# A change to a kernel

A Trainium2 kernel in raw Bass. Each change is traced through the code before it is run; then its result is given, and at the end why.

## The inputs

From the reference program:

~~~python
kernel_name = 'mk_decoder_postln_d1_seqx_r4_29a81e'
~~~

The reference program's inputs, by name, type and shape:

~~~text
x: float32 [2, 512, 1024]
pos_BxS: int32 [2, 512]
ctx_1024: float32 [2, 1024, 256]
L0_attn_Wq: float32 [1024, 1024]
L0_attn_bq: float32 [1024]
L0_attn_Wk: float32 [1024, 1024]
L0_attn_bk: float32 [1024]
L0_attn_Wv: float32 [1024, 1024]
L0_attn_bv: float32 [1024]
L0_attn_Wo: float32 [1024, 1024]
L0_attn_bo: float32 [1024]
L0_xattn_attn_read_w: float32 [256, 3, 4]
L0_xattn_attn_read_g: float32 [768]
L0_xattn_attn_read_b: float32 [768]
L0_xattn_qkv_w: float32 [3, 256, 256]
L0_xattn_attn_wod_w: float32 [264, 256]
L0_xattn_attn_wab_w: float32 [112, 256]
L0_xattn_attn_wab_b: float32 [112]
L0_xattn_attn_du_w: float32 [256, 8]
L0_xattn_attn_du_b: float32 [256]
L0_xattn_mlp_read_w: float32 [256, 2, 4]
L0_xattn_mlp_read_g: float32 [512]
L0_xattn_mlp_read_b: float32 [512]
L0_xattn_mlp_wod_w: float32 [264, 1024]
L0_xattn_mlp_wab_w: float32 [112, 1024]
L0_xattn_mlp_wab_b: float32 [112]
L0_xattn_mlp_du_w: float32 [256, 8]
L0_xattn_mlp_du_b: float32 [256]
L0_ffn_w_gate: int32 [2752, 1024]
L0_ffn_s_gate: float32 [2752]
L0_ffn_w_up: int32 [2752, 1024]
L0_ffn_s_up: float32 [2752]
L0_ffn_w_down: int32 [1024, 2752]
L0_ffn_s_down: float32 [1024]
~~~

## The kernel

This version passes the check below. Parts that the changes do not touch are left out, as marked.

~~~python
from contextlib import ExitStack
import numpy as np
import concourse.bass as bass
from concourse import mybir
F32 = mybir.dt.float32
F32R = mybir.dt.float32r
BF16 = mybir.dt.bfloat16
I32 = mybir.dt.int32
ALU = mybir.AluOpType
ACT = mybir.ActivationFunctionType
AX_X = mybir.AxisListType.X
P = 128
TOK = 1024
SEQ = 512
D = 1024
KC = D // P
NT = TOK // P
# ... lines 18 to 24 left out
HID = 256
# ... lines 26 to 29 left out
DR = 8
# ... lines 31 to 38 left out
class Chain:
    def __init__(self, eng, sem, per_turn):
        self.eng, self.sem, self.per_turn, self.start, self.n = eng, sem, per_turn, 0, 0
    def turn(self, i):
        self.start, self.n = i * self.per_turn, 0
    def __call__(self, ins):
        self.n += 1
        ins.then_inc(self.sem, 1)
        self.eng.wait_ge(self.sem, self.start + self.n)
    def full(self):
        assert self.n == self.per_turn, f"{self.n} instructions in a turn, {self.per_turn} said"
# ... lines 50 to 76 left out
    A.T = ps(f"{tag}_T", [P, 2, QB, P], F32)
# ... lines 78 to 106 left out
    def turn(h):
        _, qb, _ = step_of(h)
        pe.wait_ge(A.probs_ready, g * HALVES + h + 1)
        for j2 in range(2):
            m = 2 * h + j2
            if m >= 2:
                s = lifted_by_scalar(m - 2)
                pe.wait_ge(A.lifted_s if s else A.lifted_v,
                           g * (LIFTS_S if s else LIFTS_V) + lifts_until(m - 2, s))
            for kc in range(qb + 1):
                last = pe.transpose(A.T[:, m % 2, kc, :],
                                    A.probs[:, h % P_RING, j2, kc * P:(kc + 1) * P], ident[:, :])
            last.then_inc(A.turned, 1)
# ... lines 120 to 130 left out
        for kc in range(qb + 1):
# ... lines 132 to 173 left out
def attention_vector(dve, A, g, scale, chain, out_hi, out_lo):
    for s in range(HALVES + PV_LAG + 1):
# ... lines 176 to 194 left out
        if A.split_out and s > PV_LAG and (s - PV_LAG - 1) % 2:
            u = (s - PV_LAG - 1) // 2
            dve.wait_ge(A.out_hi, g * UNITS + u + 1)
            at = slice(u * P, (u + 1) * P)
            dve.tensor_tensor(out_lo[:, at], A.O[u % 2][:, 0:P], out_hi[:, at].bitcast(F32),
                              ALU.subtract).then_inc(A.out_lo, 1)
# ... lines 201 to 206 left out
        last = pool.tensor_tensor(p, p, A.inverse[:, h % P_RING, j2:j2 + 1].broadcast_to((P, n)), ALU.mult)
    last.then_inc(A.probs_ready, 1)
def constants(nc, sb, sem):
    C = Constants()
    C.ident = sb("ident", [P, P], F32)
    C.ident_bf = sb("ident_bf", [P, P], BF16)
    C.mask = sb("mask", [P, P], BF16)
    C.half = sb("minus_half", [P, 4], F32)
    C.eps = sb("eps", [P, 4], F32)
    made = sem("constants_made")
    with nc.Block() as block:
        @block.gpsimd
        def _(pool):
            pool.memset(C.ident[:, :], 0.0).then_inc(made, 1)
            pool.memset(C.ident_bf[:, :], 0.0).then_inc(made, 1)
            pool.memset(C.mask[:, :], 0.0).then_inc(made, 1)
            pool.memset(C.half[:, :], -0.5).then_inc(made, 1)
# ... lines 224 to 232 left out
def self_attention(nc, mem, sem, C, X, scratch):
    scale = (D // 32) ** -0.5
    with ExitStack() as ctx:
        sb, ps = mem(ctx)
# ... lines 237 to 243 left out
        Q = Heads(qh=sb("qh", [P, TOK], F32R), ql=sb("ql", [P, TOK], F32R),
# ... lines 245 to 251 left out
        x_loaded = [sem(f"x_loaded{r}") for r in range(2)]
# ... lines 253 to 258 left out
        dve_order, waits_met = sem("sa_dve_order"), sem("sa_pool_waits_met")
        with nc.Block() as block:
            @block.sync
            def _(sp):
                for m in range(3):
                    sp.dma_start(wraw[:, m, 0:D + 1], X["wqkv"][0, m]).then_inc(w_loaded[m], 16)
                for c in range(KC):
                    if c >= 2:
                        sp.wait_ge(x_lo, c - 1)
                    sp.dma_start(xraw[:, c % 2, :], X["xT"][:, c, :]).then_inc(x_loaded[c % 2], 16)
                def group(g, last):
                    if not last:
                        for m in range(3):
                            sp.wait_ge(w_split, 3 * g + m + 1)
                            sp.dma_start(wraw[:, m, 0:D + 1], X["wqkv"][g + 1, m]).then_inc(w_loaded[m], 16)
                    sp.wait_ge(A.out_hi, UNITS * (g + 1))
                    sp.dma_start(scratch["o_hi"][g], oh[:, :].bitcast(F32)).then_inc(stored_hi, 16)
                    sp.wait_ge(A.out_lo, UNITS * (g + 1))
                    sp.dma_start(scratch["o_lo"][g], ol[:, :].bitcast(F32)).then_inc(stored_lo, 16)
# ... lines 278 to 283 left out
            def _(pool):
                def split(m, g):
                    pool.wait_ge(w_loaded[m], 16 * (g + 1))
                    stand(pool, waits_met)
# ... lines 288 to 291 left out
                    pool.tensor_tensor(wl[:, m], raw, wh[:, m].bitcast(F32), ALU.subtract).then_inc(w_split, 1)
# ... lines 293 to 303 left out
            def _(pe):
                pe.wait_ge(x_lo, KC)
                with pe.Fori(0, SELF_GROUPS) as g:
                    for m in range(3):
                        pe.wait_ge(w_split, 3 * g + m + 1)
                        for half in range(2):
                            r = 2 * m + half
                            at = slice(half * SEQ, (half + 1) * SEQ)
# ... lines 312 to 314 left out
                            terms = [(w, x, c) for c in range(KC) for w, x in ((wh, xh), (wl, xh), (wh, xl))]
# ... lines 316 to 331 left out
            def _(act):
                for c in range(KC):
                    act.wait_ge(x_loaded[c % 2], 16 * (c // 2 + 1))
                    act.copy(xh[:, c, :], xraw[:, c % 2, :]).then_inc(x_hi, 1)
                with act.Fori(0, SELF_GROUPS) as g:
                    for r in range(6):
                        m, half = r // 2, r % 2
                        at = slice(half * SEQ, (half + 1) * SEQ)
                        dst = (Q.qh, Q.kh, vt)[m]
# ... lines 341 to 346 left out
            def _(dve):
                for c in range(KC):
                    dve.wait_ge(x_hi, c + 1)
                    dve.tensor_tensor(xl[:, c, :], xraw[:, c % 2, :], xh[:, c, :].bitcast(F32),
                                      ALU.subtract).then_inc(x_lo, 1)
                chain = Chain(dve, dve_order, HALVES)
                with dve.Fori(0, SELF_GROUPS) as g:
                    chain.turn(g)
                    for r in range(4):
                        m, half = r // 2, r % 2
                        at = slice(half * SEQ, (half + 1) * SEQ)
                        hi, lo = ((Q.qh, Q.ql), (Q.kh, Q.kl))[m]
                        dve.wait_ge(proj_hi, 6 * g + r + 1)
                        dve.scalar_tensor_tensor(lo[:, at], banks[r % 2][:, :], bias[:, m:m + 1],
                                                 hi[:, at].bitcast(F32), ALU.add,
                                                 ALU.subtract).then_inc(proj_lo, 1)
                    for r in range(2):
                        dve.wait_ge(v_turned, 2 * g + r + 1)
                        dve.tensor_copy(Q.v[:, 4 * r:4 * r + 4, :], A.T[:, r]).then_inc(v_ready, 1)
                    attention_vector(dve, A, g, scale, chain, oh, ol)
                    chain.full()
                    dve.wait_ge(stored_lo, 16 * (g + 1))
def rope_tables(nc, sb, sem, ctx_sb, X):
    nf = 8
    inv = (np.float32(1.0) / np.float32(10000.0) ** (np.arange(nf, dtype=np.float32) / np.float32(nf))).astype(np.float32)
    turn_parts = (6.28125, 0.0019350051879882812, 3.0199157e-07)
    magic = 12582912.0
    cos, sin = sb("cos", [P, NT, nf], F32), sb("sin", [P, NT, nf], F32)
    pos_i, pos = ctx_sb("pos_i", [P, NT], I32), ctx_sb("pos", [P, NT], F32)
    ang, k = ctx_sb("ang", [P, NT, nf], F32), ctx_sb("k", [P, NT, nf], F32)
    loaded, order, reduced, done = sem("pos_loaded"), sem("rope_order"), sem("rope_reduced"), sem("rope_done")
    with nc.Block() as block:
        @block.sync
        def _(sp):
            sp.dma_start(pos_i[:, :], X["pos"]).then_inc(loaded, 16)
        @block.vector
        def _(dve):
            chain = Chain(dve, order, 0)
            dve.wait_ge(loaded, 16)
            chain(dve.tensor_copy(pos[:, :], pos_i[:, :]))
            for f in range(nf):
                chain(dve.tensor_scalar(ang[:, :, f], pos[:, :], float(inv[f]), None, ALU.mult))
            for table, quarter in ((cos, 0.25), (sin, 0.0)):
                chain(dve.tensor_scalar(k[:, :, :], ang[:, :, :], float(1 / (2 * np.pi)), quarter, ALU.mult, ALU.add))
                chain(dve.tensor_scalar(k[:, :, :], k[:, :, :], magic, None, ALU.add))
                chain(dve.tensor_scalar(k[:, :, :], k[:, :, :], magic, None, ALU.subtract))
                src = ang
                for part in turn_parts:
                    chain(dve.scalar_tensor_tensor(table[:, :, :], k[:, :, :], -part, src[:, :, :], ALU.mult, ALU.add))
                    src = table
                chain(dve.tensor_scalar(table[:, :, :], table[:, :, :], float(2 * np.pi) * quarter, None, ALU.add))
                chain(dve.tensor_scalar(table[:, :, :], table[:, :, :], 3.1415925, -3.1415925, ALU.min, ALU.max))
            dve.sem_inc(reduced, 1)
        @block.scalar
        def _(act):
            act.wait_ge(reduced, 1)
            for t in (cos, sin):
                act.activation(t[:, :, :], t[:, :, :], ACT.Sin).then_inc(done, 1)
            act.wait_ge(done, 2)
    return cos, sin
# ... lines 407 to 417 stand in the diff
        bo = sb("bo", [P, D], F32)
        def two(name, shape, dt):
            return [sb(f"{name}{j}", shape, dt) for j in range(2)]
        oh_t, ol_t = two("oh_t", [P, KC, P], F32R), two("ol_t", [P, KC, P], F32R)
        x_t, x1 = two("x_t", [P, D], F32), two("x1", [P, D], F32)
        xt_t = two("xt_t", [P, KC, P], F32)
        yn, ynt = two("yn", [P, 3 * HID], F32), two("ynt", [P, 6, P], F32)
        qk_pad, v_pad = two("qk_pad", [P, 32, 32], F32), two("v_pad", [P, 16, 32], F32)
        qk_hi, qk_lo = two("qk_hi", [P, 8, P], F32R), two("qk_lo", [P, 8, P], F32R)
        rot = sb("rot", [P, 32, 2, 8], F32)
        rot_cross = sb("rot_cross", [P, 32, 2, 8], F32)
        stats, mv = two("stats", [P, 2, 6], F32), two("mv", [P, 2], F32)
        stats3, mv3 = two("stats3", [P, 3, 6], F32), two("mv3", [P, 2, 3], F32)
        rstd, rstd3 = two("rstd", [P, 1], F32), two("rstd3", [P, 3], F32)
# ... lines 432 to 664 stand in the diff
        slots = [Heads(qh=sb(f"xqh{s}", [P, TOK], F32R), ql=sb(f"xql{s}", [P, TOK], F32R),
                                 kh=sb(f"xkh{s}", [P, TOK], F32R), kl=sb(f"xkl{s}", [P, TOK], F32R),
                                 v=sb(f"xv{s}", [P, NT, P], F32)) for s in range(2)]
        out = sb("y_t", [P, TOK], F32)
        A = attention_buffers(sb, ps, sem, "xa", False)
        loaded = [sem(f"xqkv_loaded{s}") for s in range(2)]
        stored, dve_order = sem("y_stored"), sem("xa_dve_order")
        with nc.Block() as block:
            @block.sync
            def _(sp):
                def load(i, s):
                    g, q = 2 * i + s, slots[s]
                    for dst, src, c in ((q.qh, scratch["qk_hi"], g), (q.ql, scratch["qk_lo"], g),
                                        (q.kh, scratch["qk_hi"], g + 4), (q.kl, scratch["qk_lo"], g + 4)):
                        sp.dma_start(dst[:, :].bitcast(F32), src[c]).then_inc(loaded[s], 16)
                    sp.dma_start(q.v[:, :, :], scratch["v"].rearrange("t p n -> p t n")[:, :, bass.ds(g * P, P)]
                                 ).then_inc(loaded[s], 16)
                def turn(i, last):
                    for s in range(2):
                        g = 2 * i + s
                        sp.wait_ge(A.out_hi, UNITS * (g + 1))
                        sp.dma_start(scratch["y"][g], out[:, :]).then_inc(stored, 16)
                        if not last:
                            load(i + 1, s)
                for s in range(2):
                    load(0, s)
                with sp.Fori(0, X_GROUPS // 2 - 1) as i:
                    turn(i, False)
                turn(X_GROUPS // 2 - 1, True)
                sp.wait_ge(stored, 16 * X_GROUPS)
            @block.tensor
            def _(pe):
                with pe.Fori(0, X_GROUPS // 2) as i:
                    for s in range(2):
                        g = 2 * i + s
                        pe.wait_ge(loaded[s], 80 * (i + 1))
                        attention_tensor(pe, A, slots[s], C.ident, C.mask, C.ident_bf, g)
# ... lines 702 to 723 left out
def cross_write(nc, mem, sem, C, X, scratch):
# ... lines 725 to 728 left out
    with ExitStack() as ctx:
        sb, ps = mem(ctx)
# ... lines 731 to 734 left out
        read_w = sb("read_w2", [P, KC, 64], F32)
        gamma, beta = sb("gamma2", [P, 2 * HID], F32), sb("beta2", [P, 2 * HID], F32)
# ... lines 737 to 739 left out
        y_t, x1, low = some(G, "y_tile", [P, 4, P]), some(G, "x1_tile", [P, D]), some(G, "low", [DR + 1, P])
# ... lines 741 to 749 left out
        yn, ynt = some(G, "yn2", [P, 2 * HID]), some(G, "ynt2", [P, 4, P])
        silu = some(2, "silu", [P, HID])
        stats, mv = some(G, "stats_w", [P, 2, 6]), some(G, "mv_w", [P, 2])
        stats2, mv2 = some(G, "stats_r", [P, 2, 6]), some(G, "mv_r", [P, 2, 2])
        rstd, rstd2 = some(G, "rstd_w", [P, 1]), some(G, "rstd_r", [P, 2])
        T = ps("T4", [P, KC, P], F32)
# ... lines 756 to 767 left out
        E = {n: sem(f"w_{n}") for n in names}
        x2_stored = sem("x2_stored")
        dve_order, pool_order, act_order = sem("w_dve_order"), sem("w_pool_order"), sem("w_act_order")
        waits_met = sem("w_dve_waits_met")
# ... lines 772 to 775 left out
        with nc.Block() as block:
            @block.sync
            def _(sp):
                def load_y(i, j):
                    sp.dma_start(y_t[j][:, :, :], scratch["y"].rearrange("g p t -> p g t")[
                        :, :, bass.ds((G * i + j) * P, P)]).then_inc(y_loaded[j], 16)
                def load_x1(i, j):
                    sp.dma_start(x1[j][:, :], scratch["x1"][G * i + j]).then_inc(x1_loaded[j], 16)
                def turn(i, last):
                    if not last:
                        for j in range(G):
                            sp.wait_ge(F[0]["w_done"], G * i + j + 1)
                            load_y(i + 1, j)
                    for j in range(G):
                        if not last:
                            sp.wait_ge(E["resid_ready"], G * i + j + 1)
                            load_x1(i + 1, j)
                        sp.wait_ge(E["x2_ready"], G * i + j + 1)
                        sp.dma_start(scratch["x2"][G * i + j], h[j][:, :]).then_inc(x2_stored, 16)
                load_y(0, 0)
                for dst, src in ((wod[0][:, :, :], X["wod"][0]), (wlow[0][:, :, :], X["wlow"][0]),
                                 (wab_b[0][:, :], X["wab_b"][0]), (du[0][:, :], X["du"][0])):
                    sp.dma_start(dst, src).then_inc(first_loaded, 16)
# ... lines 799 to 802 left out
                for dst, src in ((read_w[:, :, :], X["read2"]), (gamma[:, :], X["g2"]), (beta[:, :], X["b2"]),
# ... lines 804 to 806 left out
                    sp.dma_start(dst, src).then_inc(rest_loaded, 16)
# ... lines 808 to 810 left out
                sp.wait_ge(x2_stored, 16 * NT)
            @block.tensor
            def _(pe):
# ... lines 814 to 841 left out
                def read(i, j):
                    pe.wait_ge(E["h_lifted"], G * i + j + 1)
                    if j >= 2:
                        pe.wait_ge(E["yn_normed"], G * i + j - 1)
# ... lines 846 to 848 left out
                    last.then_inc(E["read_done"], 1)
                pe.wait_ge(first_loaded, 16 * 4)
                pe.wait_ge(ones_made, G)
                with pe.Fori(0, TURNS) as i:
# ... lines 853 to 864 left out
                    for j in range(G):
                        pe.wait_ge(E["yn_ready"], G * i + j + 1)
                        if j:
                            pe.wait_ge(E["yn_lifted"], G * i + j)
# ... lines 869 to 872 left out
                        for q in range(4):
# ... lines 874 to 876 left out
                            for gu in range(2):
                                for m in range(2):
                                    for kc in range(2):
                                        at = (2 * q + m) * P
# ... lines 881 to 1085 left out
        sb, ps = mem(ctx)
# ... lines 1087 to 1106 left out
        acc_zero, ones_made, waits_met = sem("acc_zero"), sem("ffn_ones_made"), sem("ffn_pe_waits_met")
# ... lines 1108 to 1186 left out
                def turn(i, last):
                    for s in range(2):
                        present = whether_lower(i, s)
                        pe.wait_ge(w_lo, 6 * i + 2 * s + 2)
                        if s == 0:
                            pe.wait_ge(total_read, 3 * i + 1)
                        chosen(present, lambda lower: gate_up_half(i, s, 0, lower))
                        if s == 0:
                            pe.wait_ge(added, NT * i + 1)
                        total_of(i, s + 1)
                        chosen(present, lambda lower: gate_up_half(i, s, 1, lower))
                    present = whether_lower(i, 2)
                    pe.wait_ge(total_read, 3 * (i + 1))
                    chosen(present, lambda lower: [down(i, t, lower) for t in range(4)])
                    if not last:
                        pe.wait_ge(h_ready, 4 * (i + 1))
                        total_of(i + 1, 0)
                    chosen(present, lambda lower: [down(i, t, lower) for t in range(4, NT)])
# ... lines 1205 to 1224 left out
                def turn(i, last):
                    for n in (2, 3):
                        upper(i, n)
                    for n in range(4):
                        s, th = n // 2, n % 2
                        if th == 0:
                            act.wait_ge(s_loaded[s], 16 * (i + 1))
                        act.wait_ge(gu_done, 4 * i + n + 1)
                        act.activation(gate[:, n % 2, :], G[th][:, :], ACT.Silu,
                                       scale=scales[:, s, 0:1]).then_inc(gate_ready, 1)
                        act.wait_ge(h_ready, 4 * i + n + 1)
                        act.copy(hh[:, s, th * SEQ:(th + 1) * SEQ], hf[:, n % 2, :]).then_inc(h_hi, 1)
                        if n == 0:
                            for k in (4, 5):
                                upper(i, k)
                        if n == 2 and not last:
                            for k in (0, 1):
                                upper(i + 1, k)
# ... lines 1243 to 1289 left out
                def turn(i, last):
                    for n in (2, 3):
                        split(i, n)
                    for n in range(4):
                        gated(i, n)
                        if n in (0, 2):
                            read_total(i, 1 + n // 2)
                        gated_lower(i, n)
                        if n == 0:
                            for k in (4, 5):
                                split(i, k)
                        if n == 2 and not last:
                            for k in (0, 1):
                                split(i + 1, k)
                    for t in range(NT):
                        add(i, t)
                        if not last and t == 4:
                            read_total(i + 1, 0)
# ... lines 1308 to 1323 left out
        sb, _ = mem(ctx)
# ... lines 1325 to 1328 left out
        stats, mv = [sb(f"stats_f{j}", [P, 2, 6], F32) for j in range(2)], [sb(f"mv_f{j}", [P, 2], F32) for j in range(2)]
        rstd = [sb(f"rstd_f{j}", [P, 1], F32) for j in range(2)]
        scale_loaded = sem("s_down_loaded")
        x2_loaded = [sem(f"x2_loaded{j}") for j in range(2)]
        scaled, resid, stats_ready, rstd_ready, o_ready, stored = (
            sem(f"f_{n}") for n in ("scaled", "resid", "stats_ready", "rstd_ready", "o_ready", "stored"))
        dve_order, pool_order, waits_met = sem("f_dve_order"), sem("f_pool_order"), sem("f_dve_waits_met")
# ... lines 1336 to 1341 left out
                def turn(i, last):
                    for j in range(2):
                        if not last:
                            sp.wait_ge(resid, 2 * i + j + 1)
                            sp.dma_start(x2[j][:, :], scratch["x2"][2 * i + 2 + j]).then_inc(x2_loaded[j], 16)
                    for j in range(2):
                        sp.wait_ge(o_ready, 2 * i + j + 1)
                        sp.dma_start(out[2 * i + j], o[j][:, :]).then_inc(stored, 16)
# ... lines 1350 to 1388 left out
    scratch = {
        n: nc.dram_tensor(f"scratch_{n}", shape, F32, kind="Internal").ap() for n, shape in (
            ("o_hi", (SELF_GROUPS, P, TOK)), ("o_lo", (SELF_GROUPS, P, TOK)), ("x1", (NT, P, D)),
            ("qk_hi", (8, P, TOK)), ("qk_lo", (8, P, TOK)), ("v", (NT, P, 512)),
            ("y", (X_GROUPS, P, TOK)), ("x2", (NT, P, D)))}
# ... lines 1394 to 1398 left out
        def sem(name):
            taken.append(nc.alloc_semaphore(name=name))
            return taken[-1]
# ... lines 1402 to 1406 left out
        sb, _ = mem(outer)
        C = constants(nc, sb, sem)
# ... lines 1409 to 1466 left out
def kernel(**inputs):
# ... lines 1468 to 1471 left out
    aps = {k: nc.dram_tensor(f"in_{k}", v.shape, mybir.dt.from_np(v.dtype), kind="ExternalInput").ap()
           for k, v in arrays.items()}
    X = dict(aps)
# ... lines 1475 to 1480 left out
~~~

## The check

Each version is built for the chip and then run in the instruction-level simulator with its race detector on. The run must end, and the outputs must be finite and agree with the reference within bounds. A version can fail by a data race, a semaphore race, a deadlock, NaN or inf, wrong values, a read of memory that it has not written, or a refusal by the build. The simulator fills memory that was never written with NaN and refuses most reads of bytes that still belong to an earlier tile.

## Change 1, to the kernel above

~~~diff
--- before.py
+++ after.py
@@ -407,11 +407,21 @@
 def rstd_of(pool, C, out, var, n, order, done):
     order(pool.tensor_tensor(out, var, C.eps[:, 0:n], ALU.add))
     pool.tensor_tensor(out, out, C.half[:, 0:n], ALU.pow).then_inc(done, 1)
+def pipeline(eng, step):
+    LAGS = 3
+    for s in range(LAGS):
+        step(s, s, lambda lag: lag <= s)
+    with eng.Fori(0, (NT - LAGS) // 2) as i:
+        for k in range(2):
+            step(2 * i + LAGS + k, LAGS + k, lambda lag: True)
+    for s in range(LAGS + (NT - LAGS) // 2 * 2, NT + LAGS):
+        step(s, s, lambda lag: 0 <= s - lag < NT)
 def cross_read(nc, mem, sem, C, X, scratch, cos, sin):
     with ExitStack() as ctx:
         sb, ps = mem(ctx)
+        RAW = 3
         woh, wol = sb("woh", [P, KC, D], F32R), sb("wol", [P, KC, D], F32R)
-        woraw = sb("woraw", [P, 2, D], F32)
+        woraw = sb("woraw", [P, RAW, D], F32)
         read_w = sb("read_w", [P, KC, 96], F32)
         qkv_w = sb("qkv_w", [P, 2, 3, HID], F32)
         gamma, beta = sb("gamma", [P, 3 * HID], F32), sb("beta", [P, 3 * HID], F32)
@@ -432,233 +442,251 @@
         Wo, T = ps("Wo", [P, D], F32), ps("T2", [P, KC, P], F32)
         R, QKV = ps("R", [P, 2, SEQ], F32), ps("QKV", [P, 2, SEQ], F32)
         R4 = R[:, :, 0:384].rearrange("p a (c o h) -> p a c o h", c=4, o=3)
-        wo_loaded = [sem(f"wo_loaded{r}") for r in range(2)]
+        wo_loaded = [sem(f"wo_loaded{r}") for r in range(RAW)]
         wo_hi, wo_lo, weights_loaded = sem("wo_hi"), sem("wo_lo"), sem("read_weights_loaded")
         padded = sem("pads_zeroed")
         o_loaded = [sem(f"o_loaded{j}") for j in range(2)]
         x_loaded = [sem(f"x_tile_loaded{j}") for j in range(2)]
         names = ("wo_done", "xb_ready", "stats_ready", "rstd_ready", "x1_ready", "x1_turned", "x1_lifted",
                  "read_done", "stats3_ready", "rstd3_ready", "yn_scaled", "yn_ready", "yn_turned", "yn_lifted",
-                 "qkv_done", "v_copied", "rotated", "qk_turned", "qk_hi_ready", "qk_lo_ready", "resid_done",
+                 "qkv_done", "v_copied", "rotated", "qk_turned", "qk_hi_ready", "resid_done",
                  "yn_normed")
         E = {n: sem(f"r_{n}") for n in names}
-        x1_stored, v_stored, qk_stored = sem("x1_stored"), sem("v_stored"), sem("qk_stored")
-        dve_order, pool_order, waits_met = sem("r_dve_order"), sem("r_pool_order"), sem("r_dve_waits_met")
+        qk_lo_ready = sem("r_qk_lo_ready")
+        v_stored, qk_stored, x1_stored = ([sem(f"{n}_stored{j}") for j in range(2)] for n in ("v", "qk", "x1"))
+        crossed, gathered, gathered3 = sem("r_crossed"), sem("r_gathered"), sem("r_gathered3")
+        pool_order, pool_order3, waits_met = sem("r_pool_order"), sem("r_pool_order3"), sem("r_dve_waits_met")
         with nc.Block() as block:
             @block.sync
             def _(sp):
-                for n, (dst, src) in enumerate(((read_w[:, :, :], X["read1"]), (qkv_w[:, :, :, :], X["qkv_w"]),
-                                                (gamma[:, :], X["g1"]), (beta[:, :], X["b1"]), (bo[:, :], X["bo"]))):
-                    sp.dma_start(dst, src).then_inc(weights_loaded, 16)
-                for c in range(KC):
-                    if c >= 2:
-                        sp.wait_ge(wo_lo, c - 1)
-                    sp.dma_start(woraw[:, c % 2, :], X["wo"][:, c, :]).then_inc(wo_loaded[c % 2], 16)
-                def load(i, j):
-                    at = bass.ds((2 * i + j) * P, P)
+                for j in range(2):
+                    sp.sem_inc(v_stored[j], 16)
+                    sp.sem_inc(qk_stored[j], 32)
+                def load(t, j):
+                    at = bass.ds(t * P, P)
                     sp.dma_start(oh_t[j][:, :, :].bitcast(F32),
                                  scratch["o_hi"].rearrange("g p t -> p g t")[:, :, at]).then_inc(o_loaded[j], 16)
                     sp.dma_start(ol_t[j][:, :, :].bitcast(F32),
                                  scratch["o_lo"].rearrange("g p t -> p g t")[:, :, at]).then_inc(o_loaded[j], 16)
-                    sp.dma_start(x_t[j][:, :], X["x"][2 * i + j]).then_inc(x_loaded[j], 16)
-                def turn(i, last):
-                    for j in range(2):
-                        if not last:
-                            sp.wait_ge(E["wo_done"], 2 * i + j + 1)
-                            sp.wait_ge(E["x1_ready"], 2 * i + j + 1)
-                            load(i + 1, j)
-                    for j in range(2):
-                        sp.wait_ge(E["x1_ready"], 2 * i + j + 1)
-                        sp.dma_start(scratch["x1"][2 * i + j], x1[j][:, :]).then_inc(x1_stored, 16)
-                    for j in range(2):
-                        sp.wait_ge(E["v_copied"], 2 * i + j + 1)
-                        sp.dma_start(scratch["v"][2 * i + j], v_pad[j][:, :, :].rearrange("p a b -> p (a b)")
-                                     ).then_inc(v_stored, 16)
-                    for j in range(2):
-                        at = bass.ds((2 * i + j) * P, P)
-                        for ready, dst, src in ((E["qk_hi_ready"], scratch["qk_hi"], qk_hi), (E["qk_lo_ready"], scratch["qk_lo"], qk_lo)):
-                            sp.wait_ge(ready, 2 * i + j + 1)
+                    sp.dma_start(x_t[j][:, :], X["x"][t]).then_inc(x_loaded[j], 16)
+                def load_wo(c):
+                    sp.dma_start(woraw[:, c % RAW, :], X["wo"][:, c, :]).then_inc(wo_loaded[c % RAW], 16)
+                load_wo(0)
+                load(0, 0)
+                for c in range(1, KC):
+                    if c >= RAW:
+                        sp.wait_ge(wo_lo, c - RAW + 1)
+                    load_wo(c)
+                for dst, src in ((bo[:, :], X["bo"]), (read_w[:, :, :], X["read1"]), (gamma[:, :], X["g1"]),
+                                 (beta[:, :], X["b1"]), (qkv_w[:, :, :, :], X["qkv_w"])):
+                    sp.dma_start(dst, src).then_inc(weights_loaded, 16)
+                def step(s, r, active):
+                    if active(0) and active(-1):
+                        if r >= 1:
+                            sp.wait_ge(E["wo_done"], s)
+                            sp.wait_ge(E["x1_ready"], s)
+                        load(s + 1, (r + 1) % 2)
+                    if active(3):
+                        j = (r - 3) % 2
+                        at = bass.ds((s - 3) * P, P)
+                        for ready, dst, src in ((E["qk_hi_ready"], scratch["qk_hi"], qk_hi),
+                                                (qk_lo_ready, scratch["qk_lo"], qk_lo)):
+                            sp.wait_ge(ready, s - 3 + 1 + (2 if ready is qk_lo_ready else 0))
                             sp.dma_start(dst.rearrange("c p t -> p c t")[:, :, at],
-                                         src[j][:, :, :].bitcast(F32)).then_inc(qk_stored, 16)
+                                         src[j][:, :, :].bitcast(F32)).then_inc(qk_stored[j], 16)
+                    if active(0):
+                        sp.wait_ge(E["x1_ready"], s + 1)
+                        sp.dma_start(scratch["x1"][s], x1[r % 2][:, :]).then_inc(x1_stored[r % 2], 16)
+                    if active(2):
+                        sp.wait_ge(E["v_copied"], s - 2 + 1)
+                        sp.dma_start(scratch["v"][s - 2], v_pad[r % 2][:, :, :].rearrange("p a b -> p (a b)")
+                                     ).then_inc(v_stored[r % 2], 16)
+                pipeline(sp, step)
                 for j in range(2):
-                    load(0, j)
-                with sp.Fori(0, NT // 2 - 1) as i:
-                    turn(i, False)
-                turn(NT // 2 - 1, True)
-                sp.wait_ge(x1_stored, 16 * NT)
-                sp.wait_ge(v_stored, 16 * NT)
-                sp.wait_ge(qk_stored, 32 * NT)
+                    sp.wait_ge(x1_stored[j], 16 * NT // 2)
+                    sp.wait_ge(v_stored[j], 16 * NT // 2 + 16)
+                    sp.wait_ge(qk_stored[j], 32 * NT // 2 + 32)
             @block.tensor
             def _(pe):
-                pe.wait_ge(wo_lo, KC)
-                pe.wait_ge(weights_loaded, 80)
-                with pe.Fori(0, NT // 2) as i:
-                    for j in range(2):
-                        pe.wait_ge(o_loaded[j], 32 * (i + 1))
-                        if j:
-                            pe.wait_ge(E["resid_done"], 2 * i + j)
-                        for half in range(2):
-                            at = slice(half * SEQ, (half + 1) * SEQ)
-                            terms = [(o, w, c) for c in range(KC)
-                                     for o, w in ((oh_t[j], woh), (ol_t[j], woh), (oh_t[j], wol))]
-                            for n, (o, w, c) in enumerate(terms):
-                                last = pe.matmul(Wo[:, at], o[:, c, :], w[:, c, at], start=(n == 0),
-                                                 stop=(n == len(terms) - 1))
-                        last.then_inc(E["wo_done"], 1)
-                    for j in range(2):
-                        pe.wait_ge(E["x1_ready"], 2 * i + j + 1)
-                        if j:
-                            pe.wait_ge(E["x1_lifted"], 2 * i + j)
+                def project(s, j, half, part, first):
+                    at = slice(half * SEQ, (half + 1) * SEQ)
+                    for c in range(part * KC // 2, (part + 1) * KC // 2):
+                        if first and half == 0:
+                            pe.wait_ge(wo_lo, c + 1)
+                        for n, (o, w) in enumerate(((oh_t[j], woh), (ol_t[j], woh), (oh_t[j], wol))):
+                            last = pe.matmul(Wo[:, at], o[:, c, :], w[:, c, at], start=(c == 0 and n == 0),
+                                             stop=(c == KC - 1 and n == 2), skip_group_check=True)
+                    return last
+                def step(s, r, active):
+                    if active(0):
+                        pe.wait_ge(o_loaded[r % 2], 16 * (s - r % 2) + 32)
+                        if r >= 1:
+                            pe.wait_ge(E["resid_done"], s)
+                        for part in range(2):
+                            project(s, r % 2, 0, part, r == 0)
+                    if active(3):
+                        pe.wait_ge(E["rotated"], s - 3 + 1)
+                        for c in range(8):
+                            last = pe.transpose(T[:, c, :], qk_pad[(r - 3) % 2][:, 4 * c:4 * c + 4, :].rearrange(
+                                "p a b -> p (a b)"), C.ident[:, :])
+                        last.then_inc(E["qk_turned"], 1)
+                    if active(0):
+                        project(s, r % 2, 1, 0, False)
+                    if active(1):
+                        pe.wait_ge(E["x1_ready"], s - 1 + 1)
+                        pe.wait_ge(qk_lo_ready, s)
                         for c in range(KC):
-                            last = pe.transpose(T[:, c, :], x1[j][:, c * P:(c + 1) * P], C.ident[:, :])
+                            last = pe.transpose(T[:, c, :], x1[(r - 1) % 2][:, c * P:(c + 1) * P], C.ident[:, :])
                         last.then_inc(E["x1_turned"], 1)
-                    for j in range(2):
-                        pe.wait_ge(E["x1_lifted"], 2 * i + j + 1)
-                        if j:
-                            pe.wait_ge(E["yn_normed"], 2 * i + j)
+                    if active(0):
+                        project(s, r % 2, 1, 1, False).then_inc(E["wo_done"], 1)
+                    if active(1):
+                        if r == 1:
+                            pe.wait_ge(weights_loaded, 80)
+                        pe.wait_ge(E["x1_lifted"], s - 1 + 1)
+                        if r >= 2:
+                            pe.wait_ge(E["yn_normed"], s - 1)
                         for c in range(KC):
-                            last = pe.matmul(R[:, c // 4, (c % 4) * 96:(c % 4 + 1) * 96], xt_t[j][:, c, :],
+                            last = pe.matmul(R[:, c // 4, (c % 4) * 96:(c % 4 + 1) * 96], xt_t[(r - 1) % 2][:, c, :],
                                              read_w[:, c, :], start=True, stop=True)
                         last.then_inc(E["read_done"], 1)
-                    for j in range(2):
-                        pe.wait_ge(E["yn_ready"], 2 * i + j + 1)
-                        if j:
-                            pe.wait_ge(E["yn_lifted"], 2 * i + j)
+                    elif active(3):
+                        pe.wait_ge(qk_lo_ready, s)
+                    if active(2):
+                        pe.wait_ge(E["yn_ready"], s - 2 + 1)
                         for c in range(6):
-                            last = pe.transpose(T[:, c, :], yn[j][:, c * P:(c + 1) * P], C.ident[:, :])
+                            last = pe.transpose(T[:, c, :], yn[r % 2][:, c * P:(c + 1) * P], C.ident[:, :])
                         last.then_inc(E["yn_turned"], 1)
-                    for j in range(2):
-                        pe.wait_ge(E["yn_lifted"], 2 * i + j + 1)
-                        if j:
-                            pe.wait_ge(E["rotated"], 2 * i + j)
-                            pe.wait_ge(E["v_copied"], 2 * i + j)
+                        pe.wait_ge(E["yn_lifted"], s - 2 + 1)
+                        if r >= 3:
+                            pe.wait_ge(E["rotated"], s - 2)
+                            pe.wait_ge(E["v_copied"], s - 2)
                         for o in range(3):
                             for kc in range(2):
                                 last = pe.matmul(QKV[:, o // 2, (o % 2) * HID:(o % 2 + 1) * HID],
-                                                 ynt[j][:, 2 * o + kc, :], qkv_w[:, kc, o, :],
+                                                 ynt[r % 2][:, 2 * o + kc, :], qkv_w[:, kc, o, :],
                                                  start=(kc == 0), stop=(kc == 1))
                         last.then_inc(E["qkv_done"], 1)
-                    for j in range(2):
-                        pe.wait_ge(E["rotated"], 2 * i + j + 1)
-                        if j:
-                            pe.wait_ge(E["qk_hi_ready"], 2 * i + j)
-                            pe.wait_ge(E["qk_lo_ready"], 2 * i + j)
-                        for c in range(8):
-                            last = pe.transpose(T[:, c, :], qk_pad[j][:, 4 * c:4 * c + 4, :].rearrange(
-                                "p a b -> p (a b)"), C.ident[:, :])
-                        last.then_inc(E["qk_turned"], 1)
-                    pe.wait_ge(E["qk_hi_ready"], 2 * i + 2)
-                    pe.wait_ge(E["qk_lo_ready"], 2 * i + 2)
+                pipeline(pe, step)
             @block.scalar
             def _(act):
                 for c in range(KC):
-                    act.wait_ge(wo_loaded[c % 2], 16 * (c // 2 + 1))
-                    act.copy(woh[:, c, :], woraw[:, c % 2, :]).then_inc(wo_hi, 1)
+                    act.wait_ge(wo_loaded[c % RAW], 16 * (c // RAW + 1))
+                    act.copy(woh[:, c, :], woraw[:, c % RAW, :]).then_inc(wo_hi, 1)
                 act.wait_ge(padded, 4)
-                with act.Fori(0, NT // 2) as i:
-                    for j in range(2):
-                        act.wait_ge(E["x1_turned"], 2 * i + j + 1)
-                        act.copy(xt_t[j][:, :, :], T[:, :, :]).then_inc(E["x1_lifted"], 1)
-                    for j in range(2):
-                        act.wait_ge(E["yn_turned"], 2 * i + j + 1)
-                        act.copy(ynt[j][:, :, :], T[:, 0:6, :]).then_inc(E["yn_lifted"], 1)
-                    for j in range(2):
-                        act.wait_ge(E["qkv_done"], 2 * i + j + 1)
-                        act.copy(v_pad[j][:, :, 0:16], QKV[:, 1, 0:HID].rearrange("p (h d) -> p h d", h=16)
-                                 ).then_inc(E["v_copied"], 1)
-                    for j in range(2):
-                        act.wait_ge(E["qk_turned"], 2 * i + j + 1)
+                def step(s, r, active):
+                    if active(3):
+                        j = (r - 3) % 2
+                        act.wait_ge(E["qk_turned"], s - 3 + 1)
+                        act.wait_ge(qk_stored[j], 16 * (s - 3 - j) + 32)
                         act.mul(qk_hi[j][:, 0:4, :], T[:, 0:4, :], 0.25)
                         act.copy(qk_hi[j][:, 4:8, :], T[:, 4:8, :]).then_inc(E["qk_hi_ready"], 1)
-                    act.wait_ge(v_stored, 32 * (i + 1))
-                    act.wait_ge(qk_stored, 64 * (i + 1))
+                    if active(1):
+                        act.wait_ge(E["x1_turned"], s - 1 + 1)
+                        act.copy(xt_t[(r - 1) % 2][:, :, :], T[:, :, :]).then_inc(E["x1_lifted"], 1)
+                    if active(2):
+                        act.wait_ge(E["yn_turned"], s - 2 + 1)
+                        act.copy(ynt[r % 2][:, :, :], T[:, 0:6, :]).then_inc(E["yn_lifted"], 1)
+                        act.wait_ge(E["qkv_done"], s - 2 + 1)
+                        act.wait_ge(v_stored[r % 2], 8 * (s - 2 - r % 2) + 16)
+                        act.copy(v_pad[r % 2][:, :, 0:16], QKV[:, 1, 0:HID].rearrange("p (h d) -> p h d", h=16)
+                                 ).then_inc(E["v_copied"], 1)
+                pipeline(act, step)
             @block.vector
             def _(dve):
+                dve.sem_inc(qk_lo_ready, 2)
                 for c in range(KC):
                     dve.wait_ge(wo_hi, c + 1)
-                    dve.tensor_tensor(wol[:, c, :], woraw[:, c % 2, :], woh[:, c, :].bitcast(F32),
+                    dve.tensor_tensor(wol[:, c, :], woraw[:, c % RAW, :], woh[:, c, :].bitcast(F32),
                                       ALU.subtract).then_inc(wo_lo, 1)
-                chain = Chain(dve, dve_order, 10)
-                with dve.Fori(0, NT // 2) as i:
-                    chain.turn(i)
-                    for j in range(2):
-                        dve.wait_ge(E["xb_ready"], 2 * i + j + 1)
-                        dve.wait_ge(E["wo_done"], 2 * i + j + 1)
+                def step(s, r, active):
+                    if active(3):
+                        t, j = s - 3, (r - 3) % 2
+                        dve.wait_ge(E["qkv_done"], t + 1)
+                        qk = QKV[:, 0, :].rearrange("p (h s f) -> p h s f", h=32, s=2)
+                        cs, sn = cos[:, bass.ds(t, 1), :], sin[:, bass.ds(t, 1), :]
+                        dve.tensor_tensor(rot[:, :, :, :].rearrange("p h s f -> p (h s) f"),
+                                          QKV[:, 0, :].rearrange("p (h f) -> p h f", f=8),
+                                          cs.broadcast_to((P, 64, 8)), ALU.mult)
+                        dve.tensor_tensor(rot_cross[:, :, 0, :], qk[:, :, 1, :],
+                                          sn.broadcast_to((P, 32, 8)), ALU.mult)
+                        dve.tensor_tensor(rot_cross[:, :, 1, :], qk[:, :, 0, :],
+                                          sn.broadcast_to((P, 32, 8)), ALU.mult).then_inc(crossed, 1)
+                        dve.wait_ge(crossed, t + 1)
+                        dve.tensor_tensor(qk_pad[j][:, :, 0:8], rot[:, :, 0, :], rot_cross[:, :, 0, :],
+                                          ALU.subtract)
+                        dve.tensor_tensor(qk_pad[j][:, :, 8:16], rot[:, :, 1, :], rot_cross[:, :, 1, :],
+                                          ALU.add).then_inc(E["rotated"], 1)
+                        dve.wait_ge(E["qk_hi_ready"], t + 1)
+                        dve.scalar_tensor_tensor(qk_lo[j][:, 0:4, :], T[:, 0:4, :], 0.25,
+                                                 qk_hi[j][:, 0:4, :].bitcast(F32), ALU.mult, ALU.subtract)
+                        dve.tensor_tensor(qk_lo[j][:, 4:8, :], T[:, 4:8, :], qk_hi[j][:, 4:8, :].bitcast(F32),
+                                          ALU.subtract).then_inc(qk_lo_ready, 1)
+                    if active(0):
+                        j = r % 2
+                        dve.wait_ge(E["xb_ready"], s + 1)
+                        dve.wait_ge(E["wo_done"], s + 1)
                         dve.tensor_tensor(x_t[j][:, :], Wo[:, :], x_t[j][:, :], ALU.add).then_inc(E["resid_done"], 1)
-                        dve.wait_ge(E["resid_done"], 2 * i + j + 1)
+                        dve.wait_ge(E["resid_done"], s + 1)
                         dve.bn_stats(stats[j][:, 0, :], x_t[j][:, 0:SEQ])
-                        chain(dve.bn_stats(stats[j][:, 1, :], x_t[j][:, SEQ:D]))
+                        dve.bn_stats(stats[j][:, 1, :], x_t[j][:, SEQ:D]).then_inc(gathered, 1)
+                        dve.wait_ge(gathered, s + 1)
                         stand(dve, waits_met)
                         dve.bn_aggr(mv[j][:, :], stats[j][:, :, :]).then_inc(E["stats_ready"], 1)
-                    for j in range(2):
-                        dve.wait_ge(E["rstd_ready"], 2 * i + j + 1)
-                        dve.tensor_scalar(x1[j][:, :], x_t[j][:, :], mv[j][:, 0:1], rstd[j][:, 0:1],
-                                          ALU.subtract, ALU.mult).then_inc(E["x1_ready"], 1)
-                    for j in range(2):
-                        dve.wait_ge(E["read_done"], 2 * i + j + 1)
+                    if active(1):
+                        t, j = s - 1, (r - 1) % 2
+                        dve.wait_ge(E["read_done"], t + 1)
                         for o in range(3):
                             ins = dve.bn_stats(stats3[j][:, o, :], R4[:, :, :, o, :])
-                        chain(ins)
+                        ins.then_inc(gathered3, 1)
+                        dve.wait_ge(gathered3, t + 1)
                         stand(dve, waits_met)
                         for o in range(3):
                             ins = dve.bn_aggr(mv3[j][:, :, o], stats3[j][:, o, :])
                         ins.then_inc(E["stats3_ready"], 1)
-                        dve.wait_ge(E["rstd3_ready"], 2 * i + j + 1)
+                    if active(0):
+                        j = r % 2
+                        dve.wait_ge(E["rstd_ready"], s + 1)
+                        if r >= 2:
+                            dve.wait_ge(E["x1_turned"], s - 1)
+                            dve.wait_ge(x1_stored[j], 8 * (s - j))
+                        dve.tensor_scalar(x1[j][:, :], x_t[j][:, :], mv[j][:, 0:1], rstd[j][:, 0:1],
+                                          ALU.subtract, ALU.mult).then_inc(E["x1_ready"], 1)
+                    if active(1):
+                        t, j = s - 1, (r - 1) % 2
+                        dve.wait_ge(E["rstd3_ready"], t + 1)
                         for o in range(3):
                             ins = dve.tensor_scalar(
                                 yn[j][:, o * HID:(o + 1) * HID].rearrange("p (a c h) -> p a c h", a=2, c=4),
                                 R4[:, :, :, o, :], mv3[j][:, 0, o:o + 1], rstd3[j][:, o:o + 1],
                                 ALU.subtract, ALU.mult)
                         ins.then_inc(E["yn_normed"], 1)
-                    for j in range(2):
-                        dve.wait_ge(E["qkv_done"], 2 * i + j + 1)
-                        qk = QKV[:, 0, :].rearrange("p (h s f) -> p h s f", h=32, s=2)
-                        cs = cos[:, bass.ds(2 * i + j, 1), :]
-                        sn = sin[:, bass.ds(2 * i + j, 1), :]
-                        chain(dve.tensor_tensor(rot[:, :, :, :].rearrange("p h s f -> p (h s) f"),
-                                                QKV[:, 0, :].rearrange("p (h f) -> p h f", f=8),
-                                                cs.broadcast_to((P, 64, 8)), ALU.mult))
-                        chain(dve.tensor_tensor(rot_cross[:, :, 0, :], qk[:, :, 1, :],
-                                                sn.broadcast_to((P, 32, 8)), ALU.mult))
-                        chain(dve.tensor_tensor(rot_cross[:, :, 1, :], qk[:, :, 0, :],
-                                                sn.broadcast_to((P, 32, 8)), ALU.mult))
-                        dve.tensor_tensor(qk_pad[j][:, :, 0:8], rot[:, :, 0, :], rot_cross[:, :, 0, :],
-                                          ALU.subtract)
-                        dve.tensor_tensor(qk_pad[j][:, :, 8:16], rot[:, :, 1, :], rot_cross[:, :, 1, :],
-                                          ALU.add).then_inc(E["rotated"], 1)
-                        dve.wait_ge(E["rotated"], 2 * i + j + 1)
-                    for j in range(2):
-                        dve.wait_ge(E["qk_hi_ready"], 2 * i + j + 1)
-                        dve.scalar_tensor_tensor(qk_lo[j][:, 0:4, :], T[:, 0:4, :], 0.25,
-                                                 qk_hi[j][:, 0:4, :].bitcast(F32), ALU.mult, ALU.subtract)
-                        dve.tensor_tensor(qk_lo[j][:, 4:8, :], T[:, 4:8, :], qk_hi[j][:, 4:8, :].bitcast(F32),
-                                          ALU.subtract).then_inc(E["qk_lo_ready"], 1)
-                    chain.full()
-                    dve.wait_ge(x1_stored, 32 * (i + 1))
-                    dve.wait_ge(qk_stored, 64 * (i + 1))
+                pipeline(dve, step)
             @block.gpsimd
             def _(pool):
                 for t in (*qk_pad, *v_pad):
                     pool.memset(t[:, :, :], 0.0).then_inc(padded, 1)
                 pool.wait_ge(weights_loaded, 80)
-                order = Chain(pool, pool_order, 4)
-                with pool.Fori(0, NT // 2) as i:
-                    order.turn(i)
-                    for j in range(2):
-                        pool.wait_ge(x_loaded[j], 16 * (i + 1))
+                order = Chain(pool, pool_order, 1)
+                order3 = Chain(pool, pool_order3, 1)
+                def step(s, r, active):
+                    if active(0):
+                        j = r % 2
+                        order.turn(s)
+                        pool.wait_ge(x_loaded[j], 8 * (s - j) + 16)
                         pool.tensor_tensor(x_t[j][:, :], x_t[j][:, :], bo[:, :], ALU.add).then_inc(E["xb_ready"], 1)
-                    for j in range(2):
-                        pool.wait_ge(E["stats_ready"], 2 * i + j + 1)
+                        pool.wait_ge(E["stats_ready"], s + 1)
                         rstd_of(pool, C, rstd[j][:, :], mv[j][:, 1:2], 1, order, E["rstd_ready"])
-                    for j in range(2):
-                        pool.wait_ge(E["stats3_ready"], 2 * i + j + 1)
-                        rstd_of(pool, C, rstd3[j][:, :], mv3[j][:, 1, :], 3, order, E["rstd3_ready"])
-                    for j in range(2):
-                        pool.wait_ge(E["yn_normed"], 2 * i + j + 1)
+                    if active(1):
+                        t, j = s - 1, (r - 1) % 2
+                        order3.turn(t)
+                        pool.wait_ge(E["stats3_ready"], t + 1)
+                        rstd_of(pool, C, rstd3[j][:, :], mv3[j][:, 1, :], 3, order3, E["rstd3_ready"])
+                        pool.wait_ge(E["yn_normed"], t + 1)
                         pool.tensor_tensor(yn[j][:, :], yn[j][:, :], gamma[:, :], ALU.mult).then_inc(E["yn_scaled"], 1)
-                        pool.wait_ge(E["yn_scaled"], 2 * i + j + 1)
+                        pool.wait_ge(E["yn_scaled"], t + 1)
                         pool.tensor_tensor(yn[j][:, :], yn[j][:, :], beta[:, :], ALU.add).then_inc(E["yn_ready"], 1)
-                    order.full()
+                pipeline(pool, step)
 def cross_attention(nc, mem, sem, C, scratch):
     with ExitStack() as ctx:
         sb, ps = mem(ctx)
~~~

### Trace

1. Hunks in order.
 - `pipeline(eng, step)`: a three-lag schedule over NT = 8 tiles.
 - `woraw` grows from 2 to 3 slots, and `wo_loaded` becomes 3 semaphores.
 - `qk_lo_ready` starts at 2. `v_stored`, `qk_stored` and `x1_stored` become per-parity lists, the first two primed by SP. New: `crossed`, `gathered`, `gathered3`, `pool_order3`. `dve_order` goes.
 - SP, PE, ACT, DVE and Pool bodies are recast as `step`. PSUM tensors `Wo`, `T`, `R`, `QKV` (2 banks each) keep their shapes.

2. Schedule. The prologue runs s = 0, 1, 2. The loop runs i = 0, 1, giving s = 3, 4, 5, 6 with r = 3, 4, so r and s share parity. The epilogue runs s = 7..10, since 3 + 5 // 2 * 2 = 7. At s = 7 `active(-1)` tests 8 < 8 and is false, so the last load is `load(7)` at s = 6. Lag 3 reaches tile 7 at s = 10. Every tile meets each stage once.

3. Space. `woraw` adds 4 KiB. In KiB: woh/wol 64, woraw 12, read_w 3, qkv_w 6, gamma/beta 6, bo 4, oh_t/ol_t 16, x_t/x1 16, xt_t 8, yn/ynt 12, pads 12, qk_hi/lo 16, rot pair 4, making 179. Constants and statistics add about 2. That is far below 208.

4. Weight ring. SP waits `wo_lo >= c - RAW + 1`: c = 3 waits 1, so slot 0 has been read by ACT and DVE. ACT waits `16 * (c // RAW + 1)`: c = 3 waits 32 on slot 0. PE waits `wo_lo >= c + 1` in half 0 of tile 0, both parts, so half 1 finds all eight chunks. No slot is overwritten early.

5. Loads. `load(s + 1)` reuses the buffers of tile s-1 after `wo_done >= s` and `x1_ready >= s`, which cover the matmul and normalisation reads. `o_loaded[j]` waits 32, 32, 64, 64 for s = 0..3, two DMAs of 16 each. `x_loaded[j]` waits 16, 16, 32, 32. Each next load on a semaphore comes after its earlier full count was consumed.

6. Wo. Does splitting half 1 around transposes spoil its sum? Start is set only at c = 0, n = 0; half 0 and half 1 are separate 2 KiB banks, and the intervening transposes go to T's banks. The Trainium skill's PSUM page confines the `first_mm` clear to the output's own bank and quadrants, so the partial sum survives. Rewriting Wo waits `resid_done >= s`.

7. T has three users.
 - At step s, qk transposes of tile s-3 follow step s-1's yn transposes, whose reader was awaited by `yn_lifted >= s - 2` in that earlier step.
 - x1 transposes of tile s-1 wait `qk_lo_ready >= s`. With the primed 2, tile s-3's lo makes the count s, and lo itself waited `qk_hi_ready`. At s = 1, 2 the priming answers, as no qk tile exists; at s = 2 the previous x1 read was awaited by `x1_lifted >= 1`.
 - yn transposes follow `x1_lifted >= s`. At s = 9, without lag 1, the `elif` waits `qk_lo_ready >= 9`, tile 6's lo.
 So ACT and DVE reads never overlap a PE write in these banks.

8. R and QKV. R waits `yn_normed >= s - 1` from r = 2, the last reader of tile s-2. QKV waits `rotated` and `v_copied` at s-2, both readers of tile s-3. ACT reads bank 1 and DVE bank 0, so even overlapping reads are in different banks.

9. Output buffers lost their end-of-turn waits on stores.
 - `x1[j]`: DVE waits `x1_turned >= s - 1` and `x1_stored[j] >= 8 * (s - j)`: 16 at s = 2 and 3, 32 at s = 4. That is the store of tile s-2.
 - `v_pad[j]`: ACT waits `8 * (t - j) + 16`: 16 from priming at t = 0, 32 at t = 2, after tile 0's store.
 - `qk_hi[j]`: ACT waits `16 * (t - j) + 32`: 32, then 64 at t = 2, which needs both stores of tile 0 in full.
 - `qk_lo[j]` has no direct store wait on DVE. Could it be overwritten while its DMA reads? DVE waits `qk_hi_ready >= t + 1`, and ACT raised that after the count covering both DMAs, so the order is transitive.
 Final counts: 64, 80 and 160 equal 4×16, 16+4×16 and 32+4×32.

10. Primed DMA semaphores. The DMA page asks that a DMA's semaphore be 0 at first use, while `v_stored` holds 16 and `qk_stored` 32. The first DMA on each is issued only after `v_copied` or `qk_hi_ready`, which ACT raises after consuming the primed value, so increments and waits are ordered and arithmetic is consistent. Whether a checker enforces that rule is not shown; it stays a residual risk.

11. DVE hazards. Three rotation products end in `.then_inc(crossed, 1)` with a wait of t + 1; the VectorE queue is strict FIFO, so the last completion covers the first two. `gathered` and `gathered3` serve bn_aggr likewise. `mv` and `mv3` are reread after Pool's rstd, which waited their statistics. `qk_pad[j]` is rewritten after earlier `qk_hi_ready` waits, past its transposes. Pad zeroes reach DVE through ACT's `padded` wait, `yn_lifted` and `qkv_done`.

12. Pool and the remaining buffers. `order.turn(s)` gives start s with one call, so its wait is s + 1; `order3` uses t. `yn[j]` for tile s-1 is written after `read_done >= s`, later on PE than tile s-3's yn transposes. `xt_t` and `ynt` rewrites follow `x1_turned` and `yn_turned`, behind the earlier matmuls, which complete in program order. The body of `stand` is not printed.

13. Cycle test at s = 3. DVE rotates tile 0 using step 2's QKV; PE does half 0, qk transposes, half 1 part 0; ACT makes hi; DVE makes lo; PE turns x1 tile 2 and finishes Wo; DVE adds and gathers; Pool makes rstd; ACT lifts x1; PE reads; DVE gathers the three norms, makes x1 of tile 3, then yn of tile 2 after Pool's rstd3. Each wait points to an earlier item. SP issued `load(3)` at step 2 and `load(4)` before its qk waits. At s = 10 only lag 3 remains, and tile 7's QKV came at s = 9. The chain terminates.

14. Forecast. No race, cycle or wrong count was found. The riskiest new access is the `qk_lo[j]` rewrite under a running store, closed by `act.wait_ge(qk_stored[j], 16 * (s - 3 - j) + 32)` before `qk_hi_ready`. Residual doubt lies in primed DMA semaphores, unseen semaphore totals and the builder's view of `skip_group_check`. A pass is expected.

Verdict before the run: it passes the check (chance of passing: 82 in 100).

### Result

The version passed the check.

## Why change 1 passed

A near version failed with a semaphore race:

~~~text
SemaphoreRace: Activation (I-2566) waits for semaphore $138 qk_stored >= 192, which can be met by SP (I-1834) (incremented it to 176), SP (I-1836) (incremented it to 192) and also by SP (I-1848) (incremented it to 208), SP (I-1850) (incremented it to 224): on hardware the wait may pass after either.
~~~

From that version to this one (the hunks that bear on the fault; 2 others are left out):

~~~diff
--- before.py
+++ after.py
@@ -453,6 +453,6 @@
                  "yn_normed")
         E = {n: sem(f"r_{n}") for n in names}
-        qk_lo_ready, v_stored, qk_stored = sem("r_qk_lo_ready"), sem("v_stored"), sem("qk_stored")
-        x1_stored = sem("x1_stored")
+        qk_lo_ready = sem("r_qk_lo_ready")
+        v_stored, qk_stored, x1_stored = ([sem(f"{n}_stored{j}") for j in range(2)] for n in ("v", "qk", "x1"))
         crossed, gathered, gathered3 = sem("r_crossed"), sem("r_gathered"), sem("r_gathered3")
         pool_order, pool_order3, waits_met = sem("r_pool_order"), sem("r_pool_order3"), sem("r_dve_waits_met")
@@ -460,6 +460,7 @@
             @block.sync
             def _(sp):
-                sp.sem_inc(v_stored, 2 * 16)
-                sp.sem_inc(qk_stored, 2 * 32)
+                for j in range(2):
+                    sp.sem_inc(v_stored[j], 16)
+                    sp.sem_inc(qk_stored[j], 32)
                 def load(t, j):
                     at = bass.ds(t * P, P)
@@ -493,16 +494,17 @@
                             sp.wait_ge(ready, s - 3 + 1 + (2 if ready is qk_lo_ready else 0))
                             sp.dma_start(dst.rearrange("c p t -> p c t")[:, :, at],
-                                         src[j][:, :, :].bitcast(F32)).then_inc(qk_stored, 16)
+                                         src[j][:, :, :].bitcast(F32)).then_inc(qk_stored[j], 16)
                     if active(0):
                         sp.wait_ge(E["x1_ready"], s + 1)
-                        sp.dma_start(scratch["x1"][s], x1[r % 2][:, :]).then_inc(x1_stored, 16)
+                        sp.dma_start(scratch["x1"][s], x1[r % 2][:, :]).then_inc(x1_stored[r % 2], 16)
                     if active(2):
                         sp.wait_ge(E["v_copied"], s - 2 + 1)
                         sp.dma_start(scratch["v"][s - 2], v_pad[r % 2][:, :, :].rearrange("p a b -> p (a b)")
-                                     ).then_inc(v_stored, 16)
+                                     ).then_inc(v_stored[r % 2], 16)
                 pipeline(sp, step)
-                sp.wait_ge(x1_stored, 16 * NT)
-                sp.wait_ge(v_stored, 16 * NT + 2 * 16)
-                sp.wait_ge(qk_stored, 32 * NT + 2 * 32)
+                for j in range(2):
+                    sp.wait_ge(x1_stored[j], 16 * NT // 2)
+                    sp.wait_ge(v_stored[j], 16 * NT // 2 + 16)
+                    sp.wait_ge(qk_stored[j], 32 * NT // 2 + 32)
             @block.tensor
             def _(pe):
@@ -577,5 +579,5 @@
                         j = (r - 3) % 2
                         act.wait_ge(E["qk_turned"], s - 3 + 1)
-                        act.wait_ge(qk_stored, 32 * (s - 3 + 1))
+                        act.wait_ge(qk_stored[j], 16 * (s - 3 - j) + 32)
                         act.mul(qk_hi[j][:, 0:4, :], T[:, 0:4, :], 0.25)
                         act.copy(qk_hi[j][:, 4:8, :], T[:, 4:8, :]).then_inc(E["qk_hi_ready"], 1)
~~~

The easiest place to break was ACT's reuse of `qk_hi[j]` while an earlier tile's store still reads it. In the near version all tiles shared one `qk_stored`, primed to 64, and ACT waited `32 * (s - 3 + 1)`.

The message's 192 is tile 5, s = 8. Tile 3's two stores bring the count to 176 and 192, and tile 4's bring it to 208 and 224. SP issues tile 4's stores after `qk_hi_ready` and `qk_lo_ready` for tile 4, and nothing orders them after ACT's wait for tile 5 or makes tile 3's finish first. The message therefore says the wait "may pass after either". The DMA page gives the same rule: two DMAs in flight on one semaphore can fill each other's count, so each in-flight slot needs its own.

This version increments `qk_stored[j]`, and ACT waits `16 * (s - 3 - j) + 32`. For tile 5 that is 96 on semaphore 1: 32 primed, plus 32 each from tiles 1 and 3. Tile 4 counts on semaphore 0. Tile 5's own stores follow `qk_hi_ready`, which ACT raises after this wait. Both of tile 3's stores must therefore land in full. The `qk_lo` rewrite follows the same `qk_hi_ready`, so one wait protects both buffers. Chip behaviour was not run.

The trace in hindsight. The forecast was right. Step 9 decided it: it computed the per-parity waits and saw that 64 at tile 2 needs both of tile 0's stores. Steps 9 and 10 did not ask whether the next tile's store, in flight at the same time, could fill the count. That is the danger the near version shows; the separate `qk_stored[j]` closes it.

The pass settles, for the build and simulator, the doubts about primed DMA semaphores, unseen semaphore totals and `skip_group_check`. For the chip, the DMA page's "must be 0 at first DMA use" against priming `qk_stored[j]` to 32 stays open. Step 3's figure of about 2 KiB for constants and statistics was an estimate, and step 12 left `stand` unseen.

To carry over. When a pipelining change lets stores of two buffer slots be in flight together, check that every increment a wait on a completion semaphore does not count is ordered after that wait or after the increments it counts. Here one semaphore per slot, with the slot's next store issued after the wait on the previous count, ensures it.
